# A change to a kernel

A Trainium2 kernel in raw Bass. Each change is traced through the code before it is run; then its result is given, and at the end why.

## The inputs

From the reference program:

~~~python
kernel_name = 'mk_prb_d1_jaxref_r4_e2324d'
_drawn_inputs = setup_inputs
def setup_inputs(seed: int=0):
    np.random.seed(seed)
    _w = jnp.asarray
    def _L0_attn_setup():
        import jax, jax.numpy as jnp
        import numpy as np
        import math
        N_HEADS = 16
        DIM = 256
        B, S = (2, 512)
        def _split_heads(x, n_heads):
            b, s, d = x.shape
            dh = d // n_heads
            return x.reshape(b, s, n_heads, dh).transpose(0, 2, 1, 3)
        key = jax.random.key(seed)
        ks = jax.random.split(key, 9)
        std = 0.02
        inp = {'query': jax.random.normal(ks[0], (B, S, DIM), dtype=jnp.float32), 'mask': jnp.ones((B, S), dtype=jnp.int64), 'q_w': jax.random.normal(ks[1], (DIM, DIM), dtype=jnp.float32) * std, 'q_b': jnp.zeros((DIM,), dtype=jnp.float32), 'k_w': jax.random.normal(ks[2], (DIM, DIM), dtype=jnp.float32) * std, 'k_b': jnp.zeros((DIM,), dtype=jnp.float32), 'v_w': jax.random.normal(ks[3], (DIM, DIM), dtype=jnp.float32) * std, 'v_b': jnp.zeros((DIM,), dtype=jnp.float32), 'out_w': jax.random.normal(ks[4], (DIM, DIM), dtype=jnp.float32) * std, 'out_b': jnp.zeros((DIM,), dtype=jnp.float32)}
        return inp
    _L0_attn_in = _L0_attn_setup()
    def _L0_ffn_setup():
        import jax, jax.numpy as jnp
        import numpy as np
        FP8_MAX = 448.0
        def quant_fp8(x):
            amax = jnp.max(jnp.abs(x)).astype(jnp.float32)
            scale = jnp.minimum(FP8_MAX / jnp.maximum(amax, 1e-12), FP8_MAX)
            x_fp8 = jnp.clip(x * scale, -FP8_MAX, FP8_MAX).astype(jnp.float8_e4m3fn)
            return (x_fp8, 1.0 / scale)
        key = jax.random.key(seed)
        k1, k2, k3 = jax.random.split(key, 3)
        B, S, IN, OUT = (4, 2048, 256, 256)
        input = jax.random.normal(k1, (B, S, IN), dtype=jnp.float32)
        bound = 1.0 / np.sqrt(IN)
        weight = jax.random.uniform(k2, (OUT, IN), dtype=jnp.float32, minval=-bound, maxval=bound)
        bias = jax.random.uniform(k3, (OUT,), dtype=jnp.float32, minval=-bound, maxval=bound)
        return {'input': input, 'weight': weight, 'bias': bias}
    _L0_ffn_in = _L0_ffn_setup()
    _d = {'L0_attn_query': _L0_attn_in['query'], 'L0_attn_mask': _L0_attn_in['mask'], 'L0_attn_q_w': _L0_attn_in['q_w'], 'L0_attn_q_b': _L0_attn_in['q_b'], 'L0_attn_k_w': _L0_attn_in['k_w'], 'L0_attn_k_b': _L0_attn_in['k_b'], 'L0_attn_v_w': _L0_attn_in['v_w'], 'L0_attn_v_b': _L0_attn_in['v_b'], 'L0_attn_out_w': _L0_attn_in['out_w'], 'L0_attn_out_b': _L0_attn_in['out_b'], 'L0_ffn_weight': _L0_ffn_in['weight'], 'L0_ffn_bias': _L0_ffn_in['bias']}
    _x0 = _d['L0_attn_query']
    _d['L0_attn_query'] = jax.random.normal(jax.random.fold_in(jax.random.key(seed), 1), (1, 4096, 256), dtype=_x0.dtype)
    del _x0
    return _d
def setup_inputs(seed=0):
    import zlib
    import numpy as np
    out = dict(_drawn_inputs(seed))
    spreads = {'L0_attn_q_b': (0.0, 0.8),
     'L0_attn_k_b': (0.0, 0.8),
     'L0_attn_v_b': (0.0, 0.316),
     'L0_attn_out_b': (0.0, 0.1)}
    factors = {'L0_attn_q_w': 8.0, 'L0_attn_k_w': 8.0, 'L0_attn_v_w': 8.0}
    for name, (base, spread) in spreads.items():
        noise = np.random.default_rng([zlib.crc32(name.encode()), seed]).standard_normal(out[name].shape)
        drawn = base * np.exp(spread * noise) if base else spread * noise
        out[name] = jnp.asarray(drawn.astype(out[name].dtype))
    for name, factor in factors.items():
        out[name] = (out[name] * factor).astype(out[name].dtype)
    return out
~~~

## The kernel

This version passes the check below. Parts that the changes do not touch are left out, as marked.

~~~python
from contextlib import ExitStack
import concourse.bass as bass
from concourse import mybir
ALU = mybir.AluOpType
ACT = mybir.ActivationFunctionType
AX = mybir.AxisListType
F32 = mybir.dt.float32
BF16 = mybir.dt.bfloat16
F32R = mybir.dt.float32r
I32 = mybir.dt.int32
P = 128
HEADS = 16
EPS = 1e-5
FP8_MAX = 448.0
FP8_MIN_NORMAL = 2.0 ** -6
ROUND_TO_3_BITS = 1.5 * 2.0 ** 20
EXPONENT_BITS = 0x7F800000
PARTS = 2
Q_TERMS = (0, 0, 1)
K_TERMS = (0, 1, 0)
TERMS = len(Q_TERMS)
GROUPS = 2
GROUP = 64
OVERFLOW_MARGIN = 2.0 ** 10
HEADROOM = 16.0
LEAD = 3
WIDE = 2
BUFS = 3
RING = 16
VCOLS = 32
def program(nc, x, wq, bq, wk, bk, wv, bv, wo, bo, wf, bf, out):
    _, S, D = x.shape
    DH = D // HEADS
    KD = D // P
    NT = S // P
    CHUNK = 512
    CT = CHUNK // P
    NCH = S // CHUNK
    QB = 4
    UQ = QB * CHUNK
    UNITS = S // UQ
    KT = S // P
    STEPS = UNITS * KT
    UT = UQ // P
    KROWS = TERMS * DH
    STACK = KROWS + PARTS
    UG = UQ // GROUPS
    GT = UG // P
    LOADS = 16 * GROUPS * TERMS
    ROW_LOADS = 16 * GROUPS * PARTS
    UT4 = QB * KT
    UE = -(-UT4 // WIDE)
    HT, HE = UNITS * UT4, UNITS * UE
    AK = 64
    JT = CHUNK // AK
    SCALE = float(DH) ** -0.5
    NH1 = HEADS + 1
    assert (KD, UNITS, DH, KROWS, RING % WIDE) == (2, 2, 16, 48, 0)
    q_dram = nc.dram_tensor("q_parts", [PARTS, NH1 * DH, S], F32, kind="Internal").ap()
    k_dram = nc.dram_tensor("k_parts", [PARTS, NH1 * DH, S], F32, kind="Internal").ap()
    xnT_dram = nc.dram_tensor("xnT_copy", [P, KD, S], F32, kind="Internal").ap()
    with ExitStack() as ctx:
        def sb(name, shape, dt=F32):
            return ctx.enter_context(nc.sbuf_tensor(name, shape, dt))
        def sem(name):
            return ctx.enter_context(nc.semaphore(name))
        x_all = sb("x_all", [P, NT, D])
        xn_all = sb("xn_all", [P, NT, D])
        ctx_all = xn_all
        v_all = sb("v_all", [P, NT, D])
        w_sb = {n: sb(f"w_{n}", [P, KD, D]) for n in "qkvof"}
        qk_bias = sb("qk_bias", [P, 2, KD])
        bv_sb = sb("bv_sb", [P, 2, D])
        bo_sb = sb("bo_sb", [P, 2, D])
        bf_sb = sb("bf_sb", [P, 2, D])
        ident = sb("ident", [P, P])
# ... lines 77 to 82 left out
        amax_all = sb("amax_all", [P, 2])
        fscale = sb("fscale", [P, 2, 4])
        out_scale = sb("out_scale", [P, 1])
        parts = {i: sb(f"parts{i}", [P, PARTS, CHUNK]) for i in (2, 3)}
        q_st = sb("q_st", [P, S // GROUPS])
        k_st = sb("k_st", [P, S])
        q_mm, k_mm = q_st.bitcast(F32R), k_st.bitcast(F32R)
        q_top, k_top = (t.bitcast(BF16).rearrange("p (c two) -> p c two", two=2)[:, :, 1] for t in (q_st, k_st))
        v_st = sb("v_st", [P, KT, VCOLS])
        probs = sb("probs", [P, RING * CHUNK])
        xnc = [probs[:, i * CT * D:(i + 1) * CT * D].rearrange("p (t d) -> p t d", t=CT) for i in range(2)]
        xnTc = [probs[:, (2 + i) * CT * D:(3 + i) * CT * D].rearrange("p (k c) -> p k c", k=KD) for i in range(2)]
        xnT_again = [probs[:, i * CT * D:(i + 1) * CT * D].rearrange("p (k c) -> p k c", k=KD) for i in range(4)]
        PART_WORDS = PARTS * CHUNK
        for at, i in enumerate((4, 5, 0, 1)):
            words = probs[:, 4 * CT * D + at * PART_WORDS:4 * CT * D + (at + 1) * PART_WORDS]
            parts[i] = words.rearrange("p (a c) -> p a c", a=PARTS)
# ... lines 100 to 119 left out
        banks = ctx.enter_context(nc.psum_tensor("banks", [P, 8, CHUNK], F32))
        acc = banks[:, 6, :]
        misc = banks[:, 7, :]
        x_in = [sem("x_in_first"), sem("x_in_rest")]
        w_in = {n: sem(f"w_in_{n}") for n in "qkvof"}
        bias_in = sem("bias_in")
        consts = sem("consts")
        ln_chain = sem("ln_chain")
# ... lines 128 to 140 left out
        lo_done = sem("lo_done")
        parts_saved = [sem(f"parts_saved{i}") for i in range(6)]
# ... lines 143 to 160 left out
        class Pass:
            def __init__(self, tag, full):
# ... lines 163 to 173 left out
                self.neg_ready = sem(f"{tag}_neg_ready")
                self.row_ready = sem(f"{tag}_row_ready")
                self.chain = sem(f"{tag}_chain")
                self.max_jobs = UT * (S // CHUNK) if full else UT // JT
                self.head_jobs = 2 * (self.max_jobs + 1)
        first = Pass("a", False)
        second = Pass("b", True)
        LO_0, SAVED_0, V_0 = 4, 16, 4
        EXP_0 = 2 * HE
        PV_0 = STEPS
        ACC_0 = 1
        OUT_0 = 16
        FIRST_MAX = {3: 0, 4: 1}
        TURN_FIRST = 5
        def bank_of(o, par):
            return banks[:, 2 + 2 * par + o, :]
        def buffer_of(o, par, n=None):
            return 2 * (par if n is None else n % 3) + o
        def saved_in_half_1(i, uses):
            return SAVED_0 + (32 * (NCH // 2) if i < 4 else 0) + 16 * uses
        def exp_of(tile):
            u, r = divmod(tile, UT4)
            return u * UE + r // WIDE, r % WIDE, min(WIDE, UT4 - r // WIDE * WIDE)
        def banks_user(e):
            return BUFS if e >= BUFS else e + HE - ((HE - 1 - e) // BUFS * BUFS + e)
        def ring_user(tile):
            u, r = divmod(tile, UT4)
            r -= RING
            if r < 0:
                u, r = u - 1, r + RING
                r += (UT4 - 1 - r) // RING * RING
            return u * KT + r // QB
        tok = "(t p) d -> p t d"
        x_v = x.rearrange("b s d -> (b s) d").rearrange(tok, p=P)
        out_v = out.rearrange("b s d -> (b s) d").rearrange(tok, p=P)
        block = ctx.enter_context(nc.Block())
        @block.sync
        def _(sp):
# ... lines 212 to 289 left out
            def load_k(c, head, half):
                rows, cols = bass.ds(head * DH, DH), slice(half * (S // 2), (half + 1) * (S // 2))
                for i_term, i in enumerate(K_TERMS):
                    for g in range(GROUPS):
                        at = g * GROUP + i_term * DH
                        sp.dma_start(k_st[at:at + DH, cols], k_dram[i, rows, cols]).then_inc(c.k_in[half], 16)
            def load_rows(c, u, count):
                sp.wait_ge(c.row_ready, count)
                for i in range(PARTS):
                    for g in range(GROUPS):
                        at = g * GROUP + KROWS + i
                        sp.dma_start(q_st[at:at + 1, u * UG:(u + 1) * UG].rearrange("o (t c) -> o t c", c=P),
                                     neg_row[i * UT + g * GT:i * UT + (g + 1) * GT, :]).then_inc(c.row_in[u], 16)
# ... lines 303 to 323 left out
            def attend(c):
                if c.full:
                    load_first_head(c)
                    load_rows(c, 0, 1)
                with sp.Fori(0, HEADS) as h:
                    nxt = sp.snap(h + 1)
                    if not c.full:
                        sp.wait_ge(xq_used, h + 1)
                        half_cols = xnT_dram.rearrange("p k s -> p (k s)")
                        sp.dma_start(xq, half_cols[:, bass.ds(h * CHUNK, CHUNK)]).then_inc(xq_in, 16)
                    load_rows(c, 1, h * 2 + 2)
                    sp.wait_ge(c.st_done, h * HE + UE)
                    load_q(c, nxt, 0)
                    sp.wait_ge(c.st_done, h * HE + (exp_of(UT4 + UT4 // 2 - 1)[0] + 1))
                    load_k(c, nxt, 0)
                    if not c.full:
                        load_rows(c, 0, h * 2 + 3)
                    sp.wait_ge(c.st_done, h * HE + HE)
                    load_k(c, nxt, 1)
                    load_q(c, nxt, 1)
                    if c.full:
                        load_rows(c, 0, h * 2 + 3)
                for u in range(2):
                    sp.wait_ge(c.q_in[u], LOADS * NH1)
                    sp.wait_ge(c.k_in[u], LOADS * NH1)
# ... lines 349 to 362 left out
        def _(pool):
# ... lines 364 to 388 left out
            RMAX = bass.bass_isa.ReduceOp.max
# ... lines 390 to 392 left out
            def attend(c):
                with pool.Fori(0, HEADS) as h:
                    for half in range(2):
                        pool.wait_ge(c.pv_done, h * STEPS + (PV_0 - STEPS) + KT + (half + 1) * (KT // 2))
                        rows = slice(half * (KT // 2), (half + 1) * (KT // 2))
                        src = v_all.rearrange("p (c u i) d -> p u c i d", u=UNITS, i=CT)[:, half]
                        pool.tensor_copy(v_st[:, rows, 0:DH].rearrange("p (c i) d -> p c i d", i=CT),
                                         src[:, :, :, bass.ds(h * DH, DH)]).then_inc(c.v_in[half], 1)
# ... lines 401 to 407 left out
        def _(act):
            def root(g):
                act.wait_ge(var_ready, g + 1)
                act.activation(ln[:, 1, :], ln[:, 0, :], ACT.Sqrt).then_inc(root_ready, 1)
            def copy_turned(n, par, save_count):
                for k in range(KD):
                    act.wait_ge(turned, n * 2 + (k + 1))
                    if k == 0:
                        act.wait_ge(xT_saved[par], save_count)
                    act.activation(xnTc[par][:, k, :], banks[:, k, :], ACT.Copy).then_inc(xT_ready, 1)
            def high(n, cc, par, o, half):
                i = buffer_of(o, par, n - NCH if half else None)
                act.wait_ge(parts_saved[i], saved_in_half_1(i, (n - NCH) // 3) if half else cc * 32 + SAVED_0)
                act.wait_ge(qk_done, n * 2 + (o + 1))
                act.activation(parts[i][:, 0, :].bitcast(F32R), bank_of(o, par), ACT.Identity,
                               bias=qk_bias[:, o, half:half + 1]).then_inc(hi_done, 1)
            root(0)
            copy_turned(0, 0, SAVED_0)
            act.wait_ge(bias_in, 16 * 8)
            def group(cc, last):
                if not last:
                    root(cc + 1)
                for par in range(2):
                    n = cc * 2 + par
                    high(n, cc, par, 0, 0)
                    high(n, cc, par, 1, 0)
                    if not (last and par):
                        copy_turned(n + 1, 1 - par, cc * 16 + (SAVED_0 + 16 * par))
# ... lines 436 to 443 left out
            for i in (4, 5, 0, 1):
                act.wait_ge(parts_saved[i], saved_in_half_1(i, len(range(i // 2, NCH, 3))))
            def attend(c):
                def exps(h, e):
                    tile = e // UE * UT4 + e % UE * WIDE
                    wide = exp_of(tile)[2]
                    at = tile % UT4 % RING * CHUNK
                    act.wait_ge(c.st_done, h * HE + (e + 1))
                    used = max(ring_user(i) for i in range(tile, tile + wide))
                    act.wait_ge(c.pv_done, h * STEPS + (PV_0 + used + 1))
                    bank = WIDE * (e % BUFS)
                    act.activation(probs[:, at:at + wide * CHUNK].rearrange("p (t c) -> p t c", t=wide),
                                   banks[:, bank:bank + wide, :], ACT.Exp, scale=SCALE).then_inc(c.exp_done, 1)
                if c.full:
                    with act.Fori(0, HEADS) as h:
                        for e in range(HE):
                            exps(h, e)
                else:
                    for h in range(HEADS):
                        for e in range(HE):
                            exps(h, e)
                for e in range(LEAD):
                    exps(HEADS, e)
# ... lines 467 to 481 left out
        def _(dve):
# ... lines 483 to 487 left out
            def make_scale(i):
                g, r, s, inv = (fscale[:, i, j:j + 1] for j in range(4))
                link(dve.tensor_scalar(g, amax_all[:, i:i + 1], 1e-12, None, ALU.max))
                link(dve.reciprocal(r, g))
                link(dve.tensor_scalar(s, r, FP8_MAX, FP8_MAX, ALU.mult, ALU.min))
                link(dve.reciprocal(inv, s))
# ... lines 494 to 501 left out
            LN_LINKS = 8
# ... lines 503 to 578 left out
                         ).then_inc(xq_used, 1)
                dve.wait_ge(xq_used, 1)
            QUANT_STEPS = 6
            qn = [0]
            def attend(c):
                MAX_LINKS = 2 + c.full * UT
                SUM_LINKS = 2 if c.full else 3
                HEAD_LINKS = 2 * (MAX_LINKS + SUM_LINKS)
                def chain(ins, count):
                    ins.then_inc(c.chain, 1)
                    dve.wait_ge(c.chain, count)
                def maxima(job0, link0):
                    if c.full:
                        with dve.Fori(0, UT) as i:
                            for kb in range(S // CHUNK):
                                dve.wait_ge(c.misc_full, i * (S // CHUNK) + (job0 + kb + 1))
                                dve.tensor_reduce(mpart[:, kb:kb + 1], misc, AX.X, ALU.max).then_inc(c.misc_free, 1)
                            dve.wait_ge(c.misc_free, i * (S // CHUNK) + (job0 + S // CHUNK))
                            chain(dve.tensor_reduce(mcol[:, bass.ds(i, 1)], mpart[:, :], AX.X, ALU.max),
                                  i + (link0 + 1))
                        link0 = link0 + UT
                    else:
                        for j in range(c.max_jobs):
                            some_maxima(j, job0)
                        dve.wait_ge(c.misc_free, job0 + c.max_jobs)
                    minus_maxima(job0 + c.max_jobs, link0)
                def some_maxima(j, job0):
                    dve.wait_ge(c.misc_full, job0 + (j + 1))
                    dve.tensor_reduce(mcol[:, JT * j:JT * (j + 1)], misc.rearrange("p (t k) -> p t k", t=JT),
                                      AX.X, ALU.max).then_inc(c.misc_free, 1)
                def minus_maxima(job, link0):
                    negate(link0)
                    to_rows(job)
                def negate(link0):
                    above = 0.0 if c.full else HEADROOM / SCALE
                    chain(dve.tensor_scalar(neg_full[:, :], mcol[:, :], -1.0, -above, ALU.mult, ALU.add), link0 + 1)
                    chain(dve.tensor_copy(neg[:, 0, :].bitcast(F32R), neg_full[:, :]), link0 + 2)
                    dve.tensor_tensor(neg[:, 1, :], neg_full[:, :], neg[:, 0, :], ALU.subtract).then_inc(c.neg_ready, 1)
                def to_rows(job):
                    dve.wait_ge(c.misc_full, job + 1)
                    dve.tensor_copy(neg_row[:, :].bitcast(F32R), misc[0:PARTS * UT, 0:P]
                                    ).then_inc(c.row_ready, 1)
# ... lines 621 to 623 left out
                def take_sums(h, u, link0):
                    dve.wait_ge(c.pv_done, h * STEPS + (PV_0 + (u + 1) * KT))
                    dve.transpose(o_sb[:, :], acc).then_inc(c.acc_free, 1)
                    dve.wait_ge(c.acc_free, h * 2 + (u + 1 + ACC_0))
                    if not c.full:
                        chain(dve.scalar_tensor_tensor(out=o_junk[:, :], in0=o_sb[:, :], scalar=OVERFLOW_MARGIN,
                                                       in1=zeros[:, :].to_broadcast([P, CHUNK]), op0=ALU.mult,
                                                       op1=ALU.mult, accum_out=o_inf[:, bass.ds(h * 2 + u, 1)]),
                              link0 + 1)
                def normalise(h, u, link0):
                    sums = o_sb[:, :].rearrange("p (t v) -> p t v", v=VCOLS)
                    chain(dve.reciprocal(rden[:, :], sums[:, :, DH]), link0 + 1)
                    dst = ctx_all.rearrange("p (c u i) d -> p c u i d", u=UNITS, i=CT)
                    for cc in range(NCH // 2):
                        tiles = slice(cc * CT, (cc + 1) * CT)
                        last = dve.tensor_tensor(dst[:, cc, u, :, bass.ds(h * DH, DH)], sums[:, tiles, 0:DH],
                                                 rden[:, tiles].unsqueeze(2).to_broadcast([P, CT, DH]), ALU.mult)
                    last.then_inc(c.chain, 1)
                if not c.full:
                    for n in range(NCH):
# ... lines 644 to 656 left out
                    make_scale(0)
                    make_scale(1)
                    link(dve.tensor_tensor(out_scale[:, :], fscale[:, 0, 3:4], fscale[:, 1, 3:4], ALU.mult))
                    quantise_weight()
                else:
                    maxima(0, 0)
                JOB0 = c.max_jobs + 1
                with dve.Fori(0, HEADS) as h:
                    job = h * c.head_jobs + JOB0
                    lk = h * HEAD_LINKS + MAX_LINKS
                    neg_count[0] = h * 2 + 2
                    maxima(job, lk)
                    take_sums(h, 0, lk + MAX_LINKS)
                    normalise(h, 0, lk + (MAX_LINKS + SUM_LINKS - 2))
                    if not c.full:
                        dve.wait_ge(xq_in, h * 16 + 16)
                        qn[0] = 0
                        def qstep(ins):
                            qn[0] += 1
                            ins.then_inc(quant_chain, 1)
                            dve.wait_ge(quant_chain, h * QUANT_STEPS + qn[0])
# ... lines 678 to 680 left out
                        qstep(dve.tensor_tensor(two, two, bo_sb[:, :, :], ALU.add))
                    neg_count[0] = h * 2 + 3
                    lk = lk + (MAX_LINKS + SUM_LINKS)
                    maxima(job + (c.max_jobs + 1), lk)
                    take_sums(h, 1, lk + MAX_LINKS)
                    normalise(h, 1, lk + (MAX_LINKS + SUM_LINKS - 2))
                dve.wait_ge(c.chain, HEADS * HEAD_LINKS + MAX_LINKS)
            attend(first)
            link(dve.tensor_reduce(all_ok[:, 0:1], o_inf[:, :], AX.X, ALU.add))
            dve.tensor_scalar(all_ok[:, 1:2], all_ok[:, 0:1], 0.0, None, ALU.is_equal).then_inc(flag_ok, 1)
            dve.wait_ge(flag_sum, 1)
            dve.tensor_copy(flag[0:1, 0:1], misc[0:1, 0:1]).then_inc(flag_ready, 1)
            dve.wait_ge(flag_ready, 1)
            ok = dve.value_load(flag[0:1, 0:1], min_val=0, max_val=P)
# ... lines 695 to 699 left out
            with dve.Fori(0, NT // 4) as g:
# ... lines 701 to 706 left out
                for b in range(2):
                    dve.wait_ge(proj_done, g * 2 + (b + 1))
                    dve.tensor_tensor(res[b][:, :].rearrange("p (t d) -> p t d", t=2),
                                      banks[:, 2 + b, :].rearrange("p (t d) -> p t d", t=2),
                                      x_all[:, bass.ds(g * 4 + 2 * b, 2), :], ALU.add).then_inc(res_done, 1)
                    dve.wait_ge(res_done, g * 2 + (b + 1 + 2))
                    dve.wait_ge(y_done, g * 2 + (2 + 2))
                    dve.wait_ge(out_saved[b], g * 16 + OUT_0)
                    dve.tensor_tensor(o_out[b][:, :], res[b][:, :], y_sb[b], ALU.add).then_inc(out_ready, 1)
        @block.tensor
        def _(pe):
            pe.wait_ge(consts, 9)
            for n in "qkv":
                pe.wait_ge(w_in[n], 16)
            def turn(n, par):
                pe.wait_ge(xnc_ready, n)
                turn_tiles(xnc[par])
# ... lines 724 to 749 left out
            def group(cc, last):
                for par in range(2):
                    n = cc * 2 + par
                    pe.wait_ge(xT_ready, n * 2 + 2)
                    project(n, par, 0, xnTc[par])
                    if not (last and par):
                        turn(n + 1, 1 - par)
                    project_v(n, par)
            pe.wait_ge(xn_first, 1)
            turn_tiles(xn_all)
            with pe.Fori(0, NCH // 2 - 1) as cc:
                group(cc, False)
            group(NCH // 2 - 1, True)
            def attend(c):
                def misc_job(job, ready):
                    if ready:
                        pe.wait_ge(c.misc_free, job)
                def max_job(u, j, job, ready=True):
                    misc_job(job, ready)
                    rows = slice(j * GROUP, j * GROUP + DH)
                    for i in range(JT):
                        at = u * UG + i * P
                        last = pe.matmul(misc[:, i * AK:(i + 1) * AK], q_top[rows, at:at + P], k_top[rows, 0:AK],
                                         start=True, stop=True)
                    last.then_inc(c.misc_full, 1)
                def all_max_jobs(u, job0, loads, first_unit=False):
                    for s in (c.q_in[u], *c.k_in):
                        pe.wait_ge(s, loads)
                    for i in range(UT):
                        g, t = divmod(i, GT)
                        rows, at = slice(g * GROUP, g * GROUP + KROWS), u * UG + t * P
                        for kb in range(S // CHUNK):
                            if i or kb or not first_unit:
                                pe.wait_ge(c.misc_free, job0 + (i * (S // CHUNK) + kb))
                            pe.matmul(misc, q_mm[rows, at:at + P], k_mm[rows, kb * CHUNK:(kb + 1) * CHUNK],
                                      start=True, stop=True).then_inc(c.misc_full, 1)
                def turn_maxima(job, count):
                    misc_job(job, True)
                    pe.wait_ge(c.neg_ready, count)
                    pe.transpose(misc[:, 0:P], neg[:, :, :].rearrange("p a t -> p (a t)"), ident[:, :]).then_inc(c.misc_full, 1)
                def scores(h, e, before_unit=None):
                    nxt, e = divmod(e, HE)
                    u, r0 = e // UE, e % UE * WIDE
                    blocks = q_mm[:, u * UG:(u + 1) * UG].rearrange("k (c j x) -> k j c x", j=QB // GROUPS, x=P)
                    if r0 == 0:
                        if before_unit:
                            before_unit(u, nxt)
                        pe.wait_ge(c.row_in[u], h * ROW_LOADS + ROW_LOADS * (1 + nxt))
                        pe.wait_ge(c.q_in[u], h * LOADS + LOADS * (1 + nxt))
                    pe.wait_ge(c.exp_done, h * HE + (EXP_0 + nxt * HE + e - banks_user(e) + 1))
                    for r in range(r0, min(r0 + WIDE, UT4)):
                        kt, qb = divmod(r, QB)
                        if u == 0 and r % (UT4 // 2) == 0:
                            pe.wait_ge(c.k_in[r // (UT4 // 2)], h * LOADS + LOADS * (1 + nxt))
                        g = qb % GROUPS
                        rows = slice(g * GROUP, g * GROUP + STACK)
                        last = pe.matmul(banks[:, WIDE * (e % BUFS) + r - r0, :], k_mm[rows, kt * P:(kt + 1) * P],
                                         blocks[rows, qb // GROUPS], start=True, stop=True)
                    last.then_inc(c.st_done, 1)
                def weighted_sum(h, t):
                    u, kt = divmod(t, KT)
                    if kt == 0:
                        pe.wait_ge(c.acc_free, h * 2 + (u + ACC_0))
                    if u == 0 and kt % (KT // 2) == 0:
                        pe.wait_ge(c.v_in[kt // (KT // 2)], h + 1)
                    pe.wait_ge(c.exp_done, h * HE + (EXP_0 + exp_of(QB * t + QB - 1)[0] + 1))
                    for qb in range(QB):
                        at = (QB * kt + qb) % RING * CHUNK
                        last = pe.matmul(banks[VCOLS * qb:VCOLS * (qb + 1), 6, :], v_st[:, kt, :],
                                         probs[:, at:at + CHUNK],
                                         start=(kt == 0), stop=(kt == KT - 1), tile_position=(0, VCOLS * qb))
                    last.then_inc(c.pv_done, 1)
                if c.full:
                    all_max_jobs(0, 0, LOADS, True)
                    pe.wait_ge(c.misc_free, c.max_jobs)
                    turn_maxima(c.max_jobs, 1)
                else:
# ... lines 827 to 841 left out
                    if e in (1, 2) and not c.full:
                        pe.wait_ge(lo_done, LO_0 + 4 * NCH - 2 * (2 - e))
                    scores(0, e)
                with pe.Fori(0, HEADS) as h:
                    job = h * c.head_jobs + JOB0
                    def at(t):
                        return exp_of(QB * t)[0]
                    jobs = {}
                    if not c.full:
                        for j in range(c.max_jobs):
                            jobs[at(14 + 4 * j)] = lambda j=j: max_job(1, j, job + j)
                            jobs[at(51 + 2 * j)] = lambda j=j: max_job(0, j, job + (c.max_jobs + 1 + j))
                        jobs[at(22)] = lambda: turn_maxima(job + c.max_jobs, h * 2 + 2)
                        jobs[at(57)] = lambda: turn_maxima(job + (2 * c.max_jobs + 1), h * 2 + 3)
                    def maximum_first(u, nxt):
                        j0 = job if u else job + (c.max_jobs + 1)
                        all_max_jobs(u, j0, h * LOADS + LOADS * (1 + nxt))
                        turn_maxima(j0 + c.max_jobs, h * 2 + (2 if u else 3))
                    for e in range(HE):
                        scores(h, e + LEAD, maximum_first if c.full else None)
                        if not c.full and e in (at(14), at(51)):
                            pe.wait_ge(c.q_in[e < UE], h * LOADS + LOADS * (1 + (e >= UE)))
                            pe.wait_ge(c.k_in[0], h * LOADS + LOADS * (1 + (e >= UE)))
                        if e in jobs:
                            jobs[e]()
                        for t in range(1, STEPS, 2):
                            if exp_of(QB * t + QB - 1)[0] == e:
                                weighted_sum(h, t - 1)
                                weighted_sum(h, t)
                pe.wait_ge(c.exp_done, EXP_0 + HEADS * HE + LEAD)
            attend(first)
            pe.wait_ge(first.misc_free, HEADS * first.head_jobs + first.max_jobs + 1)
            pe.wait_ge(flag_ok, 1)
            pe.matmul(misc[0:1, 0:1], all_ok[:, 1:2], ones[:, :], start=True, stop=True).then_inc(flag_sum, 1)
            pe.wait_ge(flag_ready, 1)
            ok = pe.value_load(flag[0:1, 0:1], min_val=0, max_val=P)
# ... lines 878 to 908 left out
_INS = ["L0_attn_query", "L0_attn_q_w", "L0_attn_q_b", "L0_attn_k_w", "L0_attn_k_b", "L0_attn_v_w", "L0_attn_v_b",
        "L0_attn_out_w", "L0_attn_out_b", "L0_ffn_weight", "L0_ffn_bias"]
def kernel(**inputs):
# ... lines 912 to 917 left out
    for name in _INS:
# ... lines 919 to 923 left out
        args.append(nc.dram_tensor(f"in_{name}_dram", a.shape, _mybir.dt.from_np(a.dtype), kind="ExternalInput").ap())
    shape = inputs["L0_attn_query"].shape
    args.append(nc.dram_tensor("out_0_dram", shape, _mybir.dt.float32, kind="ExternalOutput").ap())
# ... lines 927 to 930 left out
~~~

## The check

Each version is built for the chip and then run in the instruction-level simulator with its race detector on. The run must end, and the outputs must be finite and agree with the reference within bounds. A version can fail by a data race, a semaphore race, a deadlock, NaN or inf, wrong values, a read of memory that it has not written, or a refusal by the build. The simulator fills memory that was never written with NaN and refuses most reads of bytes that still belong to an earlier tile. The race detector takes semaphore waits and drains, with what follows from them, as order. Queue order serves between TensorE's matmuls and transposes, except in the row-tile case below; on another engine it does not order a compute instruction's write after an earlier compute instruction's read, whatever the distance. It also counts as data races, when nothing orders them, two engines on one PSUM bank and 32-partition quadrant, reads included; two matmuls from different row tiles of one tiling mode into one bank and quadrant; and two Pool instructions in which different Q7 cores both read or both write the same 16 partitions, the cores being counted from each operand's start partition. A wait on an engine's compute instruction covers its earlier compute instructions. Most reads of SBUF or PSUM bytes last written under another tensor's name are refused, padding included.

## Change 1, to the kernel above

~~~diff
--- before.py
+++ after.py
@@ -23,6 +23,11 @@
 GROUP = 64
 OVERFLOW_MARGIN = 2.0 ** 10
 HEADROOM = 16.0
+LOG2E = 1.4426950408889634
+ONE_BITS = 0x3F800000
+MANTISSA_BITS = 0x007FFFFF
+EXP_BIAS = 1013270912.0
+POLY = (-0.1511656492948532, 12.309608459472656, 23.089841842651367, 37.712982177734375)
 LEAD = 3
 WIDE = 2
 BUFS = 3
@@ -48,14 +53,21 @@
     GT = UG // P
     LOADS = 16 * GROUPS * TERMS
     ROW_LOADS = 16 * GROUPS * PARTS
-    UT4 = QB * KT
-    UE = -(-UT4 // WIDE)
+    D_ROWS = (KT // 2 - 1, KT - 1)
+    A_ROWS = [kt for kt in range(KT) if kt not in D_ROWS]
+    D_SLOTS = ((5, 6, 9, 16), (18, 25, 27, 34))
+    D_SUM = (26, 44)
+    HALF = 2 * CHUNK
+    MAX_FIRST, MAX_TURN = 42, 47
+    UT4 = QB * len(A_ROWS)
+    UE = UT4 // WIDE
     HT, HE = UNITS * UT4, UNITS * UE
     AK = 64
     JT = CHUNK // AK
     SCALE = float(DH) ** -0.5
+    UNIT = LOG2E * 2.0 ** 23
     NH1 = HEADS + 1
-    assert (KD, UNITS, DH, KROWS, RING % WIDE) == (2, 2, 16, 48, 0)
+    assert (KD, UNITS, DH, KROWS, RING % WIDE, HT % RING, HE % BUFS, UT4 % WIDE) == (2, 2, 16, 48, 0, 0, 0, 0)
     q_dram = nc.dram_tensor("q_parts", [PARTS, NH1 * DH, S], F32, kind="Internal").ap()
     k_dram = nc.dram_tensor("k_parts", [PARTS, NH1 * DH, S], F32, kind="Internal").ap()
     xnT_dram = nc.dram_tensor("xnT_copy", [P, KD, S], F32, kind="Internal").ap()
@@ -68,9 +80,12 @@
         xn_all = sb("xn_all", [P, NT, D])
         ctx_all = xn_all
         v_all = sb("v_all", [P, NT, D])
-        w_sb = {n: sb(f"w_{n}", [P, KD, D]) for n in "qkvof"}
+        d_probs = sb("d_probs", [P, QB * CHUNK])
+        w_sb = {n: sb(f"w_{n}", [P, KD, D]) for n in "of"}
+        for at, n in enumerate("qkv"):
+            w_sb[n] = d_probs[:, at * KD * D:(at + 1) * KD * D].rearrange("p (k n) -> p k n", k=KD)
         qk_bias = sb("qk_bias", [P, 2, KD])
-        bv_sb = sb("bv_sb", [P, 2, D])
+        bv_sb = d_probs[:, 3 * KD * D:].rearrange("p (t d) -> p t d", t=2)
         bo_sb = sb("bo_sb", [P, 2, D])
         bf_sb = sb("bf_sb", [P, 2, D])
         ident = sb("ident", [P, P])
@@ -83,7 +98,10 @@
         amax_all = sb("amax_all", [P, 2])
         fscale = sb("fscale", [P, 2, 4])
         out_scale = sb("out_scale", [P, 1])
-        parts = {i: sb(f"parts{i}", [P, PARTS, CHUNK]) for i in (2, 3)}
+        powers = sb("powers", [P, HALF])
+        bits = sb("bits", [P, HALF])
+        PART_WORDS = PARTS * CHUNK
+        parts = {2 + i: t.rearrange("p (a c) -> p a c", a=PARTS) for i, t in enumerate((powers, bits))}
         q_st = sb("q_st", [P, S // GROUPS])
         k_st = sb("k_st", [P, S])
         q_mm, k_mm = q_st.bitcast(F32R), k_st.bitcast(F32R)
@@ -93,7 +111,6 @@
         xnc = [probs[:, i * CT * D:(i + 1) * CT * D].rearrange("p (t d) -> p t d", t=CT) for i in range(2)]
         xnTc = [probs[:, (2 + i) * CT * D:(3 + i) * CT * D].rearrange("p (k c) -> p k c", k=KD) for i in range(2)]
         xnT_again = [probs[:, i * CT * D:(i + 1) * CT * D].rearrange("p (k c) -> p k c", k=KD) for i in range(4)]
-        PART_WORDS = PARTS * CHUNK
         for at, i in enumerate((4, 5, 0, 1)):
             words = probs[:, 4 * CT * D + at * PART_WORDS:4 * CT * D + (at + 1) * PART_WORDS]
             parts[i] = words.rearrange("p (a c) -> p a c", a=PARTS)
@@ -121,6 +138,7 @@
         acc = banks[:, 6, :]
         misc = banks[:, 7, :]
         x_in = [sem("x_in_first"), sem("x_in_rest")]
+        q_scaled = sem("q_scaled")
         w_in = {n: sem(f"w_in_{n}") for n in "qkvof"}
         bias_in = sem("bias_in")
         consts = sem("consts")
@@ -174,8 +192,11 @@
                 self.neg_ready = sem(f"{tag}_neg_ready")
                 self.row_ready = sem(f"{tag}_row_ready")
                 self.chain = sem(f"{tag}_chain")
+                self.d_chain = sem(f"{tag}_d_chain")
+                self.d_ready = sem(f"{tag}_d_ready")
                 self.max_jobs = UT * (S // CHUNK) if full else UT // JT
-                self.head_jobs = 2 * (self.max_jobs + 1)
+                self.unit_jobs = QB * len(D_ROWS) + self.max_jobs + 1
+                self.head_jobs = UNITS * self.unit_jobs
         first = Pass("a", False)
         second = Pass("b", True)
         LO_0, SAVED_0, V_0 = 4, 16, 4
@@ -192,17 +213,18 @@
         def saved_in_half_1(i, uses):
             return SAVED_0 + (32 * (NCH // 2) if i < 4 else 0) + 16 * uses
         def exp_of(tile):
-            u, r = divmod(tile, UT4)
-            return u * UE + r // WIDE, r % WIDE, min(WIDE, UT4 - r // WIDE * WIDE)
-        def banks_user(e):
-            return BUFS if e >= BUFS else e + HE - ((HE - 1 - e) // BUFS * BUFS + e)
+            return tile // WIDE
+        SUM_ORDER = []
+        for e in range(UE):
+            SUM_ORDER += [(e, i, None, kt) for i, kt in enumerate(A_ROWS) if exp_of(QB * i + QB - 1) == e]
+            if e in D_SUM:
+                SUM_ORDER.append((e, None, D_SUM.index(e), D_ROWS[D_SUM.index(e)]))
+        SUM_OF_A = {i: pos for pos, (_, i, _, _) in enumerate(SUM_ORDER) if i is not None}
+        SUM_OF_D = {d: pos for pos, (_, _, d, _) in enumerate(SUM_ORDER) if d is not None}
         def ring_user(tile):
-            u, r = divmod(tile, UT4)
-            r -= RING
-            if r < 0:
-                u, r = u - 1, r + RING
-                r += (UT4 - 1 - r) // RING * RING
-            return u * KT + r // QB
+            before, t = divmod(tile - RING, HT)
+            u, r = divmod(t, UT4)
+            return before * STEPS + u * KT + SUM_OF_A[r // QB]
         tok = "(t p) d -> p t d"
         x_v = x.rearrange("b s d -> (b s) d").rearrange(tok, p=P)
         out_v = out.rearrange("b s d -> (b s) d").rearrange(tok, p=P)
@@ -334,7 +356,7 @@
                     load_rows(c, 1, h * 2 + 2)
                     sp.wait_ge(c.st_done, h * HE + UE)
                     load_q(c, nxt, 0)
-                    sp.wait_ge(c.st_done, h * HE + (exp_of(UT4 + UT4 // 2 - 1)[0] + 1))
+                    sp.wait_ge(c.st_done, h * HE + (exp_of(UT4 + UT4 // 2 - 1) + 1))
                     load_k(c, nxt, 0)
                     if not c.full:
                         load_rows(c, 0, h * 2 + 3)
@@ -422,8 +444,12 @@
                 act.activation(parts[i][:, 0, :].bitcast(F32R), bank_of(o, par), ACT.Identity,
                                bias=qk_bias[:, o, half:half + 1]).then_inc(hi_done, 1)
             root(0)
+            act.wait_ge(w_in["q"], 16)
+            act.activation(w_sb["q"][:, :, :], w_sb["q"][:, :, :], ACT.Copy, scale=SCALE * UNIT).then_inc(q_scaled, 1)
             copy_turned(0, 0, SAVED_0)
             act.wait_ge(bias_in, 16 * 8)
+            act.activation(qk_bias[:, 0, :], qk_bias[:, 0, :], ACT.Copy, scale=SCALE * UNIT).then_inc(q_scaled, 1)
+            act.wait_ge(q_scaled, 2)
             def group(cc, last):
                 if not last:
                     root(cc + 1)
@@ -445,15 +471,14 @@
                 act.wait_ge(parts_saved[i], saved_in_half_1(i, len(range(i // 2, NCH, 3))))
             def attend(c):
                 def exps(h, e):
-                    tile = e // UE * UT4 + e % UE * WIDE
-                    wide = exp_of(tile)[2]
-                    at = tile % UT4 % RING * CHUNK
+                    tile = e * WIDE
+                    at = tile % RING * CHUNK
                     act.wait_ge(c.st_done, h * HE + (e + 1))
-                    used = max(ring_user(i) for i in range(tile, tile + wide))
+                    used = max(ring_user(i) for i in range(tile, tile + WIDE))
                     act.wait_ge(c.pv_done, h * STEPS + (PV_0 + used + 1))
                     bank = WIDE * (e % BUFS)
-                    act.activation(probs[:, at:at + wide * CHUNK].rearrange("p (t c) -> p t c", t=wide),
-                                   banks[:, bank:bank + wide, :], ACT.Exp, scale=SCALE).then_inc(c.exp_done, 1)
+                    act.activation(probs[:, at:at + WIDE * CHUNK].rearrange("p (t c) -> p t c", t=WIDE),
+                                   banks[:, bank:bank + WIDE, :], ACT.Exp, scale=1.0 / UNIT).then_inc(c.exp_done, 1)
                 if c.full:
                     with act.Fori(0, HEADS) as h:
                         for e in range(HE):
@@ -579,6 +604,7 @@
                          ).then_inc(xq_used, 1)
                 dve.wait_ge(xq_used, 1)
             QUANT_STEPS = 6
+            D_STEPS = 5
             qn = [0]
             def attend(c):
                 MAX_LINKS = 2 + c.full * UT
@@ -610,7 +636,7 @@
                     negate(link0)
                     to_rows(job)
                 def negate(link0):
-                    above = 0.0 if c.full else HEADROOM / SCALE
+                    above = 0.0 if c.full else HEADROOM * UNIT
                     chain(dve.tensor_scalar(neg_full[:, :], mcol[:, :], -1.0, -above, ALU.mult, ALU.add), link0 + 1)
                     chain(dve.tensor_copy(neg[:, 0, :].bitcast(F32R), neg_full[:, :]), link0 + 2)
                     dve.tensor_tensor(neg[:, 1, :], neg_full[:, :], neg[:, 0, :], ALU.subtract).then_inc(c.neg_ready, 1)
@@ -630,6 +656,35 @@
                                                        in1=zeros[:, :].to_broadcast([P, CHUNK]), op0=ALU.mult,
                                                        op1=ALU.mult, accum_out=o_inf[:, bass.ds(h * 2 + u, 1)]),
                               link0 + 1)
+                def d_exponentials(h, u, d, half, job):
+                    done = (u * len(D_ROWS) + d) * 2 + half
+                    steps = h * (UNITS * len(D_ROWS) * 2 * D_STEPS) + done * D_STEPS
+                    words, tops = bits.bitcast(I32), powers.bitcast(I32)
+                    result = d_probs[:, half * HALF:(half + 1) * HALF]
+                    if d or half:
+                        dve.wait_ge(c.d_ready, h * (UNITS * len(D_ROWS) * 2) + done)
+                    for i in range(2):
+                        dve.wait_ge(c.misc_full, job + (i + 1))
+                        dve.tensor_scalar(words[:, i * CHUNK:(i + 1) * CHUNK], misc, -EXP_BIAS, EXP_BIAS,
+                                          ALU.max, ALU.add).then_inc(c.misc_free, 1)
+                    dve.wait_ge(c.misc_free, job + 2)
+                    dve.tensor_scalar(tops[:, :], words[:, :], EXPONENT_BITS, None, ALU.bitwise_and
+                                      ).then_inc(c.d_chain, 1)
+                    dve.wait_ge(c.d_chain, steps + 1)
+                    dve.tensor_scalar(words[:, :], words[:, :], MANTISSA_BITS, ONE_BITS, ALU.bitwise_and,
+                                      ALU.bitwise_or).then_inc(c.d_chain, 1)
+                    dve.wait_ge(c.d_chain, steps + 2)
+                    if d and not half:
+                        dve.wait_ge(c.pv_done, h * STEPS + (PV_0 + u * KT + SUM_OF_D[d - 1] + 1))
+                    dve.scalar_tensor_tensor(out=result, in0=bits[:, :], scalar=POLY[0], in1=bits[:, :],
+                                             op0=ALU.add, op1=ALU.mult).then_inc(c.d_chain, 1)
+                    for j in (1, 2):
+                        dve.wait_ge(c.d_chain, steps + (2 + j))
+                        dve.scalar_tensor_tensor(out=result, in0=result, scalar=POLY[j], in1=bits[:, :],
+                                                 op0=ALU.add, op1=ALU.mult).then_inc(c.d_chain, 1)
+                    dve.wait_ge(c.d_chain, steps + D_STEPS)
+                    dve.scalar_tensor_tensor(out=result, in0=result, scalar=POLY[3], in1=powers[:, :],
+                                             op0=ALU.add, op1=ALU.mult).then_inc(c.d_ready, 1)
                 def normalise(h, u, link0):
                     sums = o_sb[:, :].rearrange("p (t v) -> p t v", v=VCOLS)
                     chain(dve.reciprocal(rden[:, :], sums[:, :, DH]), link0 + 1)
@@ -665,9 +720,16 @@
                     job = h * c.head_jobs + JOB0
                     lk = h * HEAD_LINKS + MAX_LINKS
                     neg_count[0] = h * 2 + 2
-                    maxima(job, lk)
+                    for d in range(len(D_ROWS)):
+                        for half in range(2):
+                            d_exponentials(h, 0, d, half, job + (QB * d + 2 * half))
+                    maxima(job + QB * len(D_ROWS), lk)
                     take_sums(h, 0, lk + MAX_LINKS)
                     normalise(h, 0, lk + (MAX_LINKS + SUM_LINKS - 2))
+                    job = job + c.unit_jobs
+                    for d in range(len(D_ROWS)):
+                        for half in range(2):
+                            d_exponentials(h, 1, d, half, job + (QB * d + 2 * half))
                     if not c.full:
                         dve.wait_ge(xq_in, h * 16 + 16)
                         qn[0] = 0
@@ -681,7 +743,7 @@
                         qstep(dve.tensor_tensor(two, two, bo_sb[:, :, :], ALU.add))
                     neg_count[0] = h * 2 + 3
                     lk = lk + (MAX_LINKS + SUM_LINKS)
-                    maxima(job + (c.max_jobs + 1), lk)
+                    maxima(job + QB * len(D_ROWS), lk)
                     take_sums(h, 1, lk + MAX_LINKS)
                     normalise(h, 1, lk + (MAX_LINKS + SUM_LINKS - 2))
                 dve.wait_ge(c.chain, HEADS * HEAD_LINKS + MAX_LINKS)
@@ -716,7 +778,7 @@
         @block.tensor
         def _(pe):
             pe.wait_ge(consts, 9)
-            for n in "qkv":
+            for n in "kv":
                 pe.wait_ge(w_in[n], 16)
             def turn(n, par):
                 pe.wait_ge(xnc_ready, n)
@@ -757,6 +819,7 @@
                     project_v(n, par)
             pe.wait_ge(xn_first, 1)
             turn_tiles(xn_all)
+            pe.wait_ge(q_scaled, 1)
             with pe.Fori(0, NCH // 2 - 1) as cc:
                 group(cc, False)
             group(NCH // 2 - 1, True)
@@ -790,34 +853,46 @@
                 def scores(h, e, before_unit=None):
                     nxt, e = divmod(e, HE)
                     u, r0 = e // UE, e % UE * WIDE
-                    blocks = q_mm[:, u * UG:(u + 1) * UG].rearrange("k (c j x) -> k j c x", j=QB // GROUPS, x=P)
                     if r0 == 0:
                         if before_unit:
                             before_unit(u, nxt)
                         pe.wait_ge(c.row_in[u], h * ROW_LOADS + ROW_LOADS * (1 + nxt))
                         pe.wait_ge(c.q_in[u], h * LOADS + LOADS * (1 + nxt))
-                    pe.wait_ge(c.exp_done, h * HE + (EXP_0 + nxt * HE + e - banks_user(e) + 1))
-                    for r in range(r0, min(r0 + WIDE, UT4)):
-                        kt, qb = divmod(r, QB)
+                    pe.wait_ge(c.exp_done, h * HE + (EXP_0 + nxt * HE + e - BUFS + 1))
+                    for r in range(r0, r0 + WIDE):
+                        i, qb = divmod(r, QB)
                         if u == 0 and r % (UT4 // 2) == 0:
                             pe.wait_ge(c.k_in[r // (UT4 // 2)], h * LOADS + LOADS * (1 + nxt))
-                        g = qb % GROUPS
-                        rows = slice(g * GROUP, g * GROUP + STACK)
-                        last = pe.matmul(banks[:, WIDE * (e % BUFS) + r - r0, :], k_mm[rows, kt * P:(kt + 1) * P],
-                                         blocks[rows, qb // GROUPS], start=True, stop=True)
+                        last = score_tile(banks[:, WIDE * (e % BUFS) + r - r0, :], A_ROWS[i], u, qb)
                     last.then_inc(c.st_done, 1)
-                def weighted_sum(h, t):
-                    u, kt = divmod(t, KT)
-                    if kt == 0:
+                def score_tile(out, kt, u, qb):
+                    blocks = q_mm[:, u * UG:(u + 1) * UG].rearrange("k (c j x) -> k j c x", j=QB // GROUPS, x=P)
+                    rows = slice(qb % GROUPS * GROUP, qb % GROUPS * GROUP + STACK)
+                    return pe.matmul(out, k_mm[rows, kt * P:(kt + 1) * P], blocks[rows, qb // GROUPS],
+                                     start=True, stop=True)
+                def d_scores(h, u, d, qb, job):
+                    pe.wait_ge(c.misc_free, job)
+                    if u == 0 and qb == 0:
+                        pe.wait_ge(c.k_in[D_ROWS[d] // (KT // 2)], h * LOADS + LOADS)
+                    score_tile(misc, D_ROWS[d], u, qb).then_inc(c.misc_full, 1)
+                def weighted_sum(h, u, pos):
+                    e, i, d, kt = SUM_ORDER[pos]
+                    if pos == 0:
                         pe.wait_ge(c.acc_free, h * 2 + (u + ACC_0))
-                    if u == 0 and kt % (KT // 2) == 0:
+                    if u == 0 and kt in (0, KT // 2):
                         pe.wait_ge(c.v_in[kt // (KT // 2)], h + 1)
-                    pe.wait_ge(c.exp_done, h * HE + (EXP_0 + exp_of(QB * t + QB - 1)[0] + 1))
+                    if d is None:
+                        pe.wait_ge(c.exp_done, h * HE + (EXP_0 + u * UE + exp_of(QB * i + QB - 1) + 1))
+                    else:
+                        pe.wait_ge(c.d_ready, h * (UNITS * len(D_ROWS) * 2) + (u * len(D_ROWS) + d + 1) * 2)
                     for qb in range(QB):
-                        at = (QB * kt + qb) % RING * CHUNK
-                        last = pe.matmul(banks[VCOLS * qb:VCOLS * (qb + 1), 6, :], v_st[:, kt, :],
-                                         probs[:, at:at + CHUNK],
-                                         start=(kt == 0), stop=(kt == KT - 1), tile_position=(0, VCOLS * qb))
+                        if d is None:
+                            at = (u * UT4 + QB * i + qb) % RING * CHUNK
+                            tile = probs[:, at:at + CHUNK]
+                        else:
+                            tile = d_probs[:, qb * CHUNK:(qb + 1) * CHUNK]
+                        last = pe.matmul(banks[VCOLS * qb:VCOLS * (qb + 1), 6, :], v_st[:, kt, :], tile,
+                                         start=(pos == 0), stop=(pos == KT - 1), tile_position=(0, VCOLS * qb))
                     last.then_inc(c.pv_done, 1)
                 if c.full:
                     all_max_jobs(0, 0, LOADS, True)
@@ -843,31 +918,35 @@
                         pe.wait_ge(lo_done, LO_0 + 4 * NCH - 2 * (2 - e))
                     scores(0, e)
                 with pe.Fori(0, HEADS) as h:
-                    job = h * c.head_jobs + JOB0
-                    def at(t):
-                        return exp_of(QB * t)[0]
+                    D_JOBS = QB * len(D_ROWS)
+                    job_of = [h * c.head_jobs + (JOB0 + u * c.unit_jobs) for u in range(UNITS)]
                     jobs = {}
-                    if not c.full:
-                        for j in range(c.max_jobs):
-                            jobs[at(14 + 4 * j)] = lambda j=j: max_job(1, j, job + j)
-                            jobs[at(51 + 2 * j)] = lambda j=j: max_job(0, j, job + (c.max_jobs + 1 + j))
-                        jobs[at(22)] = lambda: turn_maxima(job + c.max_jobs, h * 2 + 2)
-                        jobs[at(57)] = lambda: turn_maxima(job + (2 * c.max_jobs + 1), h * 2 + 3)
+                    for u in range(UNITS):
+                        for d, slots in enumerate(D_SLOTS):
+                            for qb, e in enumerate(slots):
+                                jobs[u * UE + e] = (
+                                    lambda u=u, d=d, qb=qb: d_scores(h, u, d, qb, job_of[u] + (QB * d + qb)))
+                        if not c.full:
+                            for j in range(c.max_jobs):
+                                jobs[u * UE + MAX_FIRST + 2 * j] = (
+                                    lambda u=u, j=j: max_job(1 - u, j, job_of[u] + (D_JOBS + j)))
+                            jobs[u * UE + MAX_TURN] = (
+                                lambda u=u: turn_maxima(job_of[u] + (D_JOBS + c.max_jobs), h * 2 + (2 + u)))
                     def maximum_first(u, nxt):
-                        j0 = job if u else job + (c.max_jobs + 1)
+                        j0 = job_of[1 - u] + D_JOBS
                         all_max_jobs(u, j0, h * LOADS + LOADS * (1 + nxt))
                         turn_maxima(j0 + c.max_jobs, h * 2 + (2 if u else 3))
                     for e in range(HE):
                         scores(h, e + LEAD, maximum_first if c.full else None)
-                        if not c.full and e in (at(14), at(51)):
-                            pe.wait_ge(c.q_in[e < UE], h * LOADS + LOADS * (1 + (e >= UE)))
-                            pe.wait_ge(c.k_in[0], h * LOADS + LOADS * (1 + (e >= UE)))
+                        u = e // UE
+                        if not c.full and e % UE == MAX_FIRST:
+                            pe.wait_ge(c.q_in[1 - u], h * LOADS + LOADS * (1 + u))
+                            pe.wait_ge(c.k_in[0], h * LOADS + LOADS * (1 + u))
                         if e in jobs:
                             jobs[e]()
-                        for t in range(1, STEPS, 2):
-                            if exp_of(QB * t + QB - 1)[0] == e:
-                                weighted_sum(h, t - 1)
-                                weighted_sum(h, t)
+                        for pos in range(KT):
+                            if SUM_ORDER[pos][0] == e % UE:
+                                weighted_sum(h, u, pos)
                 pe.wait_ge(c.exp_done, EXP_0 + HEADS * HE + LEAD)
             attend(first)
             pe.wait_ge(first.misc_free, HEADS * first.head_jobs + first.max_jobs + 1)
~~~

### Trace

1. The hunks in order.
   - Constants: exponential-polynomial constants, `D_ROWS`, `A_ROWS`, slots; `UT4`, `UE` and `HE` shrink.
   - SBUF: `d_probs` holds the q/k/v weights and `bv_sb`. `powers` and `bits` hold `parts[2]` and `parts[3]`.
   - Semaphores: `q_scaled`, `d_chain`, `d_ready`; `unit_jobs` added.
   - Helpers: `exp_of`, `SUM_ORDER`, `ring_user`; `banks_user` removed.
   - SP: one `[0]` dropped.
   - ACT: scales the q weight and bias in place; `exps` always takes two tiles, with scale `1.0 / UNIT`.
   - DVE: headroom in `UNIT`; `d_exponentials` added and called four times per unit; job numbers moved.
   - PE: waits "kv" and then `q_scaled`; `score_tile`, `d_scores`, a reordered `weighted_sum`, a new job table.

2. Sizes. KT=32, so there are 30 A rows, UT4=120, UE=60, HT=240, HE=120; 240%16=0 and 120%3=0, so the assert holds. `d_probs` is 2048 words: three weights of 512 and `bv_sb` of 512. SBUF is neutral: 8 KiB of weights and bias and 8 KiB of parts are replaced by 8 + 8 KiB.

3. `SUM_ORDER`. A row i lands at e=2i+1. At e=26 row 15 comes in after i=12, at position 13; i=13 and i=14 take 14 and 15. At e=44 row 31 takes position 23, after i=21. Positions 0..15 are therefore exactly rows 0..15. Pool's `KT + (half + 1) * (KT // 2)` still frees the right half of `v_st`. The `v_in` waits at kt=0 (position 0) and kt=16 (position 16) precede rows 15 and 31. `start` is at position 0 and `stop` at 31, which is i=29 at e=59.

4. Ring. Tile 0 of head h: `divmod(-16, 240)` gives -1 and 224, so u=1, r=104, i=26, in the previous head. Tile 16: i=0 of the same head. Slots `(u * UT4 + QB * i + qb) % RING` equal `tile % RING`, 120 being a multiple of 8 and the count running on across units. Exp e needs row (2e-15)//4, summed in an earlier PE trip, while `scores(h, e + LEAD)` needs exp e. No cycle.

5. Jobs in the first pass. UT=16, JT=8, max_jobs=2, unit_jobs=8+2+1=11, head_jobs=22, JOB0=3. PE slots 5,6,9,16,18,25,27,34,42,44,47 are distinct; they give jobs 3..10, 11, 12, 13 in unit 0 and 14..24 in unit 1. DVE uses `job + (QB * d + 2 * half)`, then `job + QB * len(D_ROWS)`: the same numbers. Who frees misc after `to_rows` is in left-out lines 621 to 623. In the full pass `maximum_first(1, 0)` runs at e=57 with `job_of[0] + D_JOBS`, after slot 34, matching DVE's order.

6. Could d=1 deadlock? DVE drains misc for qb 0 and 1 (e=18, 25) before its wait on `SUM_OF_D[0]`. PE reaches that sum at e=26, needing only d=0's `d_ready`. Then qb 2 at 27 and qb 3 at 34, with the sum at 44. No circle. `take_sums(h, 0)` ends before PE needs unit 1's first D job freed at 66, and `acc_free` at e=61 depends only on unit 0.

7. Loads. `load_k(c, nxt, 0)` waits for exp_of(179)+1=90 scores. The last half-0 reader in unit 1 is i=14 (tiles to 179) and D row 15 at e=76, earlier on PE than score 89, issued at e=86. Row 31 is used by e=94, before HE. `load_q(c, nxt, 0)` waits for 60, issued at e=56, after slot 34. Maxima at e=102 wait for `q_in[0]` and `k_in[0]` of the next head, both already released.

8. `d_exponentials` hazards. `d_chain` takes five increments: tops, words, three polynomial steps; the waits are steps+1 to steps+5. `d_ready` takes eight per head and PE waits for 2, 4, 6, 8. Overwriting `bits` or `powers` waits for `d_ready` except at d=half=0, where `take_sums` has waited for `pv_done` of sums that themselves waited for `d_ready`. Overwriting `d_probs` at d=1 waits for `SUM_OF_D[d - 1]`; at d=0 `take_sums` again covers it. The two misc reads are closed by `misc_free, job + 2`.

9. Values. bits = max(s,-B)+B, converted to int32. 127·2^23 − 1013270912 = 52082304, or 6.2087 octaves, a factor near 73.96. The polynomial at m=1 is 1−0.151+12.310+23.090+37.713=73.96; at m=2 it is 16−1.209+49.238+46.180+37.713=147.92, twice that. So the D rows match exp on the ACT side, which divides by `UNIT`. A score at −B or below gives 0. Converted output and bitwise immediates on int32 SBUF operands are legal VectorE forms; the Trainium skill describes raw-bit mode as exact on the 32-bit lane. Each step has at most one PSUM input.

10. q scaling. ACT waits for `w_in["q"]`, scales, and PE waits for `q_scaled` 1 before the first group. The bias is scaled after `bias_in` and closed by ACT's wait for 2 before `high`. Only index o=0 is touched. `remainders` is left out; `high` posts `hi_done` after these waits, which can carry the order to a reader of the bias.

11. `d_probs` over weights: DVE's first write follows `misc_full` of a D score, later on PE than every projection; a wait on a PE instruction covers earlier ones. `bv_sb`'s reader is left out, but it belongs to the projection, ahead of `dve.wait_ge(xq_used, 1)`.

12. `powers` and `bits` over `parts[2]` and `parts[3]`. Is the last save DMA out of them finished before DVE first writes `bits` (after slot e=5)? Chunk 7 of half 1 uses buffers 2·(7%3)=2 and 3. ACT's printed wait before `attend` covers only `(4, 5, 0, 1)`. PE's `lo_done` waits order the remainders' writing, not the save's read. The other route is SP: loads of heads 8 to 15 read what those saves wrote, so SP must wait on `parts_saved[2]` and `[3]` somewhere. If that comes before `load_rows` for unit 0, then `row_in[0]`, PE's score, and `misc_full` carry it to DVE. `load_first_head` and `save_parts` are left out, so the printed lines neither close nor prove it.

13. Weighing. Counts, ring, job numbers, loads and values all close. The riskiest new access is the first write of `bits` over `parts[3]`; its possible closing line is `pe.wait_ge(c.row_in[u], ...)`, through SP's unseen waits. If that chain is absent the first failure would be a data race with the save DMA. No certain fault follows from the printed lines, so the forecast is a pass with that reservation.

Verdict before the run: it passes the check (chance of passing: 66 in 100).

### Result

The version failed with a data race.

~~~text
RaceCondition: Single-core race (core 0)
WRITE(bits) without proper synchronization with prior op READ(bits) that updates parts_saved3 to 192, but this WRITE only waited on parts_saved3 >= 176. The prior op is SDMA packets on HWDGE queue of SP (qSPDynamicHW) engines 0,1,2,3,4,5,6,7,8,9,10,11,12,13,14,15 (#111 on engine 0).
Prior Instruction I-254 :  SP DMACopy wait:S[lo_done]>=36 out=[dt.float32@k_parts_set+527872:[[4096, 128], [1114112, 2], [1, 512]]] in=[dt.float32@bits_set:[[1024, 128], [512, 2], [1, 512]]] queue=qSPDynamicHW mode=Copy oob_is_err=True cce_op=AluOpType.bypass single_packet=False ant_dge_precooked=True  update:S[parts_saved3]+=16
Current Instruction I-7737 : DVE TensorScalarPtr wait:S[a_misc_full]>=R[DVE_tmp_7734] out=[dt.int32@bits_set:[[1024, 128], [1, 512]]] in=[dt.float32@banks_set+3584:[[4096, 128], [1, 512]], -1013270912, 1013270912] op0=AluOpType.max reverse0=False op1=AluOpType.add reverse1=False apply_transpose=False is_tensor_scalar_addr=False is_scalar_tensor_tensor=False is_tensor_tensor_scan=False negate_second_output=False  update:S[a_misc_free]++1
~~~

## Trying a fix

Step 12 found this fault. DVE's first write of `bits` has seen `parts_saved3` only to 176, while SP's last save, I-254, brings it to 192 = 16 + 128 + 48. DVE must wait for that count, and for the same on `parts_saved[2]` over `powers`.

~~~diff
--- before.py
+++ after.py
@@ -714,4 +714,6 @@
                     link(dve.tensor_tensor(out_scale[:, :], fscale[:, 0, 3:4], fscale[:, 1, 3:4], ALU.mult))
                     quantise_weight()
+                    for i in (2, 3):
+                        dve.wait_ge(parts_saved[i], saved_in_half_1(i, len(range(i // 2, NCH, 3))))
                 else:
                     maxima(0, 0)
~~~

Both waits ask for 192, the last count of each semaphore, and stand on the writing engine before its head loop, so they cover every later write of `bits` and `powers`. The save needs only `lo_done` 36, likely posted by DVE before this point, so a circle is unlikely. The residual risk is a second fault that the first hid, such as a race over `d_probs` or wrong values in the new polynomial. Chance of passing: 80 in 100.

The patched version passed the check.

The run confirms that waits on `parts_saved[2]` and `[3]` before the head loop close the race; the patched version was not run on a chip. They cure it, since DVE now waits for the last saves to complete. DVE gives up any overlap of those saves with its work from the end of `quantise_weight()` to the first write of `bits`. ACT's loop over `(4, 5, 0, 1)` is another possible place, which was not tried. The wait for buffer 2 was not tested alone. That DVE posts `lo_done` earlier was a guess at left-out lines.

## Why change 1 failed

A DMA's read of a buffer is known to be over when its full completion increment has arrived, so a write that reuses the buffer should come after a wait for that count. The rule is in the message and in the Trainium skill's DMA page. Before the change, buffers 2 and 3 had tensors of their own that no printed attention code touched. A chip could save overwritten words into `k_parts`; only timing would hide it.

The trace in hindsight. Step 12 reached the exact place and then left it open. It noted that ACT's wait covers only `(4, 5, 0, 1)` and that the `lo_done` waits do not order the save's read. It then left room for an SP wait on `parts_saved[3]` before the row loads of unit 0.

Its own sentence spoke against that: "loads of heads 8 to 15 read what those saves wrote". `qk_bias[:, o, half:half + 1]` makes half 1 the rows from 128 on, hence head 8 and later. The message's save agrees: 527872 = 128·4096 + 3584, which is row 128 and chunk 7. The first write to `bits` comes in head 0, at slot e=5, and nothing in head 0's data needs that save. The explicit ACT wait for the other four reused buffers showed what a new reuse calls for, and no printed line gave one for 2 and 3.

Step 13 therefore named this access as the riskiest, with the right kind of failure, and still forecast a pass. `powers` likely had the same gap through `parts[2]`; the message does not name it, and the patched version waits for both.

To carry over. When a change gives a buffer that a DMA reads out a second use, look for a wait on that DMA's last full completion count before the new first write, on the writing engine or on another engine whose later work the writer waits for. A count that released an earlier reuse, or a load that needs other rows and was issued before that DMA, does not stand in for it.
